# A change to a kernel

A Trainium2 kernel in Tile for eight cores. Each change is traced through the code before it is run; then its result is given, and at the end why.

## The inputs

From the reference program:

~~~python
kernel_name = 'mk_hybrid_d1_jaxref_r8_1bcb6a'
~~~

The reference program's inputs, by name, type and shape, before any split over the cores:

~~~text
L0_attn_a_hidden_states: bfloat16 [4, 512, 256]
L0_attn_a_Wq: bfloat16 [256, 256]
L0_attn_a_bq: bfloat16 [256]
L0_attn_a_Wk: bfloat16 [256, 256]
L0_attn_a_bk: bfloat16 [256]
L0_attn_a_Wv: bfloat16 [256, 256]
L0_attn_a_bv: bfloat16 [256]
L0_attn_a_Wo: bfloat16 [256, 256]
L0_attn_a_bo: bfloat16 [256]
L0_attn_a_latent_keys: bfloat16 [64, 256]
L0_attn_b_Wq: bfloat16 [256, 256]
L0_attn_b_Wk: bfloat16 [256, 256]
L0_attn_b_Wv: bfloat16 [256, 256]
L0_attn_b_Wo: bfloat16 [256, 256]
L0_attn_b_Wg1: bfloat16 [8, 256]
L0_attn_b_Wg2: bfloat16 [256, 8]
L0_attn_b_o_norm_weight: bfloat16 [8]
L0_ffn_Wsh_up: bfloat16 [2, 256, 128]
L0_ffn_Wsh_down: bfloat16 [2, 128, 256]
L0_ffn_Wrt_up: bfloat16 [16, 256, 128]
L0_ffn_Wrt_down: bfloat16 [16, 128, 256]
L0_ffn_W_router: bfloat16 [256, 16]
~~~

## The kernel

This version passes the check below. Lines that stand in the diff are not repeated here, as marked.

~~~python
import math
import numpy as np
import ml_dtypes
import concourse.bass as bass
from concourse import mybir
from concourse.replica_groups import get_cc_xor_peer_info
F32 = mybir.dt.float32
BF16 = mybir.dt.bfloat16
F16 = mybir.dt.float16
ALU = mybir.AluOpType
ACTF = mybir.ActivationFunctionType
AX = mybir.AxisListType
BIG = 1e30
MASK16 = 60000.0
N_EXP = 16
PTW = 768
OFF_A, OFF_B = 64, 576
Q_LO = (0, 64, 128, 192)
def input_shard_spec():
    return {"L0_attn_a_hidden_states": (("core_a", "core_b"), None, None)}
def _parity_tables():
    inv = 1.0 / 10000.0 ** (np.arange(0, 8, 2, dtype=np.float32) / np.float32(8))
    out = np.zeros((2, 128, 128), np.float32)
    r = np.arange(128)
    for p in range(2):
        for t in range(2):
            chunk = 2 * (4 * t + r // 32) + p
            pos = (chunk * 32 + r % 32).astype(np.float32)
            f = pos[:, None] * inv[None, :].astype(np.float32)
            c, s = np.cos(f), np.sin(f)
            sc = np.float32(1.0 / math.sqrt(8))
            out[p, :, 32 + t * 8:32 + t * 8 + 8] = np.concatenate([c, c], 1) * sc
            out[p, :, 48 + t * 8:48 + t * 8 + 8] = np.concatenate([-s, s], 1) * sc
            for n in range(16):
                b, w = n // 4, n % 4
                kc = 2 * (2 * b + w % 2) + (p if w < 2 else 1 - p)
                out[p, :, t * 16 + n] = np.where(kc == chunk, BIG, np.where(kc > chunk, -BIG, 0.0))
        for b in range(4):
            w = r // 32
            kc = 2 * (2 * b + w % 2) + np.where(w < 2, p, 1 - p)
            pos = (kc * 32 + r % 32).astype(np.float32)
            f = pos[:, None] * inv[None, :].astype(np.float32)
            c, s = np.cos(f), np.sin(f)
            out[p, :, 64 + b * 8:64 + b * 8 + 8] = np.concatenate([c, c], 1)
            out[p, :, 96 + b * 8:96 + b * 8 + 8] = np.concatenate([-s, s], 1)
    return out
def _const_tables():
    r = np.arange(128)
    ident = np.eye(128, dtype=np.float32)
    tri = np.where(np.arange(64)[None, :] >= (r % 64)[:, None], 3.0e38, 0.0)
    ind = (r[:, None] // 32 == np.arange(4)[None, :]) / 32.0
    m8 = (r[:, None] // 16 == np.arange(8)[None, :]) * 1.0
    m16 = (r[:, None] // 8 == np.arange(16)[None, :]) * 1.0
    kc = np.zeros((128, 4, 24), np.float32)
    for b in range(4):
        kc[r, b, 4 * b + r // 32] = -MASK16
        kc[:, b, 16] = 256.0
    e0 = np.zeros((128, 128), np.float32)
    e0[0] = 1.0
    rsc = np.where((r % 32 >= 8) & (r % 32 < 24), MASK16, 1.0).astype(np.float32)[:, None]
    t16 = np.concatenate([ident, ind, kc.reshape(128, 96), e0], 1).astype(np.float16)
    tb = np.concatenate([ident, tri, m8, m16], 1).astype(ml_dtypes.bfloat16)
    return t16, tb, rsc
def kernel(tc, ins, outs):
    from contextlib import ExitStack
    nc = tc.nc
    with ExitStack() as es:
        _body(tc, nc, ins, outs[0], es)
def _body(tc, nc, ins, out, es):
    V, S, G, T = nc.vector, nc.scalar, nc.gpsimd, nc.tensor
    W = {k.replace("L0_", ""): v for k, v in ins.items()}
    cpool = es.enter_context(tc.sbuf_pool(name="const", bufs=1))
    wpool = es.enter_context(tc.sbuf_pool(name="work", bufs=2))
    spool = es.enter_context(tc.sbuf_pool(name="small", bufs=4))
    mpool = es.enter_context(tc.sbuf_pool(name="mid", bufs=4))
    psum = es.enter_context(tc.psum_pool(name="psum", bufs=6))
    pacc = es.enter_context(tc.psum_pool(name="pacc", bufs=1))
    def ct(shape, dt=BF16, name=None):
# ... lines 79 to 88 stand in the diff
    for t in range(2):
        nc.sync.dma_start(
# ... lines 91 to 109 stand in the diff
    e0 = t16[:, 228:356]
    def load2(name, eng):
# ... lines 112 to 137 stand in the diff
    wo_b = load2("attn_b_Wo", nc.sync)
    wg1 = ct([8, 256], name="wg1")
# ... lines 140 to 168 stand in the diff
    latT = ct([128, 2, 64], name="latT")
    V.tensor_copy(out=latT[:], in_=pt[:])
    latbd = ct([128, 2, 8, 64], name="latbd")
    for j in range(2):
        V.tensor_tensor(
            out=latbd[:, j],
            in0=latT[:, j].unsqueeze(1).to_broadcast([128, 8, 64]),
# ... lines 176 to 204 stand in the diff
            T.matmul(
                pb[:, u],
                lhsT=latbd[:, j, (kt % 4) * 2:(kt % 4) * 2 + 2, :],
                rhs=woTa[:, j],
                start=True, stop=True,
# ... lines 210 to 368 stand in the diff
        inc0 = bin(peer.peer_dma_mask).count("1")
        cc.remote_dma(
            xpar[:].rearrange("p k t -> p (k t)"), xown[:].rearrange("p k t -> p (k t)"),
# ... lines 372 to 378 stand in the diff
    def rope(pq, dst, cmp, ctl, stl):
        a = wpool.tile([128, 32, 8], F32, name="ra")
        b = wpool.tile([128, 32, 8], F32, name="rb")
        V.tensor_tensor(out=a[:], in0=pq, in1=ctl.unsqueeze(1).to_broadcast([128, 32, 8]), op=ALU.mult)
        V.tensor_tensor(out=b[:, :, 0:4], in0=pq[:, :, 4:8], in1=stl[:, 0:4].unsqueeze(1).to_broadcast([128, 32, 4]), op=ALU.mult)
# ... lines 384 to 403 stand in the diff
            T.matmul(pkv[:], lhsT=xkv[:, k, b], rhs=wkv[:, k], start=(k == 0), stop=(k == 1))
        rope(
            pkv[:, 0:256].rearrange("p (h d) -> p h d", d=8), Kt[:, b, :, 0:8], kc[:, b].rearrange("p (h d) -> p h d", d=8),
            ptab[:, 64 + 8 * b:72 + 8 * b], ptab[:, 96 + 8 * b:104 + 8 * b],
        )
# ... lines 409 to 524 stand in the diff
~~~

## The check

Each version is built for the chip and then run in the instruction-level simulator with its race detector on. The run must end, and the outputs must be finite and agree with the reference within bounds. A version can fail by a data race, a semaphore race, a deadlock, NaN or inf, wrong values, a read of memory that it has not written, or a refusal by the build. The simulator fills memory that was never written with NaN and refuses most reads of bytes that still belong to an earlier tile. Tile gives a tile its slot at its first write; tiles of one tag take their slots in the order in which the code first writes them, while other ready work may be reordered; a deadlock over slots is found when the kernel is built. The race detector takes semaphore waits and drains, with what follows from them, as order. Queue order serves between TensorE's matmuls and transposes, except in the row-tile case below; on another engine it does not order a compute instruction's write after an earlier compute instruction's read, whatever the distance. It also counts as data races, when nothing orders them, two engines on one PSUM bank and 32-partition quadrant, reads included; two matmuls from different row tiles of one tiling mode into one bank and quadrant; and two Pool instructions in which different Q7 cores both read or both write the same 16 partitions, the cores being counted from each operand's start partition. A wait on an engine's compute instruction covers its earlier compute instructions. Most reads of SBUF or PSUM bytes last written under another tensor's name are refused, padding included.

## Change 1, to the kernel above

~~~diff
--- before.py
+++ after.py
@@ -79,10 +79,14 @@
         return cpool.tile(shape, dt, name=name)
     def ps(shape, dt=F32, name="ps"):
         return psum.tile(shape, dt, tag="ps", name=name)
+    prep_n = [0]
+    def ps2(shape, dt=F32, name="psp"):
+        prep_n[0] ^= 1
+        return pacc.tile(shape, dt, tag=f"acc{prep_n[0]}", name=name)
     xown = ct([128, 2, 256], F16, name="xown")
     xpar = ct([128, 2, 256], F16, name="xpar")
     xkv = ct([128, 2, 4, 2, 64], F16, name="xkv")
-    gath = ct([128, 8, 2, 256], name="gath")
+    gath = ct([128, 2, 8, 256], name="gath")
     par = nc.sync.snap(nc.sync.partition_id() % 2)
     xin = ct([128, 2, 256], name="xin")
     xsrc = W["attn_a_hidden_states"][0].rearrange("(t i q s) d -> q t i s d", t=2, i=4, q=2, s=32)
@@ -91,19 +95,16 @@
             out=xin[:, t, :],
             in_=xsrc[bass.ds(par, 1), t].rearrange("q i s d -> (q i) s d"),
         )
-    ptab_d = nc.inline_tensor(_parity_tables(), name="parity_tables")
-    ptab = ct([128, 128], F32, name="ptab")
-    nc.sync.dma_start(out=ptab[:], in_=ptab_d[bass.ds(par, 1)].rearrange("q p f -> (q p) f"))
     t16_np, tb_np, rsc_np = _const_tables()
     tb_d = nc.inline_tensor(tb_np, name="const_bf16")
     t16_d = nc.inline_tensor(t16_np, name="const_f16")
     rsc_d = nc.inline_tensor(rsc_np, name="const_f32")
+    ptab_d = nc.inline_tensor(_parity_tables(), name="parity_tables")
     tb = ct([128, tb_np.shape[1]], name="tb")
-    nc.scalar.dma_start(out=tb[:], in_=tb_d[:])
     t16 = ct([128, t16_np.shape[1]], F16, name="t16")
-    nc.scalar.dma_start(out=t16[:], in_=t16_d[:])
     rsc = ct([128, 1], F32, name="rsc")
-    nc.scalar.dma_start(out=rsc[:], in_=rsc_d[:])
+    ptab = ct([128, 128], F32, name="ptab")
+    lat = ct([64, 256], name="lat")
     ident, tri, m8, m16 = tb[:, 0:128], tb[:, 128:192], tb[:, 192:200], tb[:, 200:216]
     ident16, ind = t16[:, 0:128], t16[:, 128:132]
     kconst = t16[:, 132:228].rearrange("p (b c) -> p b c", b=4)
@@ -112,26 +113,23 @@
         t = ct([128, 2, 256], name="w_" + name)
         eng.dma_start(out=t[:], in_=W[name].rearrange("(t p) f -> p t f", p=128))
         return t
-    lat = ct([64, 256], name="lat")
+    nc.scalar.dma_start(out=tb[:], in_=tb_d[:])
     nc.scalar.dma_start(out=lat[:], in_=W["attn_a_latent_keys"][:, :])
     wq_a = load2("attn_a_Wq", nc.scalar)
+    nc.scalar.dma_start(out=t16[:], in_=t16_d[:])
+    bqv = ct([128, 2, 2], name="bqv")
+    nc.scalar.dma_start(out=bqv[:, 0, :], in_=W["attn_a_bq"].rearrange("(t p) -> p t", p=128))
     wo_a = load2("attn_a_Wo", nc.scalar)
     wv_a = load2("attn_a_Wv", nc.scalar)
-    bqv = ct([128, 2, 2], name="bqv")
-    nc.scalar.dma_start(out=bqv[:, 0, :], in_=W["attn_a_bq"].rearrange("(t p) -> p t", p=128))
-    nc.scalar.dma_start(out=bqv[:, 1, :], in_=W["attn_a_bv"].rearrange("(t p) -> p t", p=128))
+    nc.sync.dma_start(out=bqv[:, 1, :], in_=W["attn_a_bv"].rearrange("(t p) -> p t", p=128))
     bo = ct([1, 256], name="bo")
-    nc.scalar.dma_start(out=bo[:], in_=W["attn_a_bo"].rearrange("(o f) -> o f", o=1))
+    nc.sync.dma_start(out=bo[:], in_=W["attn_a_bo"].rearrange("(o f) -> o f", o=1))
     wr = ct([128, 2, 16], name="wr")
     nc.sync.dma_start(out=wr[:], in_=W["ffn_W_router"].rearrange("(p k) e -> p k e", k=2))
     wup = ct([128, 18, 2, 128], name="wup")
     wdn = ct([128, 18, 256], name="wdn")
     nc.sync.dma_start(out=wup[:, 0:2], in_=W["ffn_Wsh_up"].rearrange("e (p k) d -> p e k d", k=2))
     nc.sync.dma_start(out=wdn[:, 0:2], in_=W["ffn_Wsh_down"].rearrange("e p h -> p e h"))
-    for q in range(2):
-        sl = slice(8 * q, 8 * q + 8)
-        nc.sync.dma_start(out=wup[:, 2 + 8 * q:10 + 8 * q], in_=W["ffn_Wrt_up"][sl].rearrange("e (p k) d -> p e k d", k=2))
-        nc.sync.dma_start(out=wdn[:, 2 + 8 * q:10 + 8 * q], in_=W["ffn_Wrt_down"][sl].rearrange("e p h -> p e h"))
     wq_b = load2("attn_b_Wq", nc.sync)
     wk_b = load2("attn_b_Wk", nc.sync)
     wv_b = load2("attn_b_Wv", nc.sync)
@@ -140,29 +138,49 @@
     nc.sync.dma_start(out=wg1[:], in_=W["attn_b_Wg1"][:, :])
     wg2 = ct([128, 2, 8], name="wg2")
     nc.sync.dma_start(out=wg2[:], in_=W["attn_b_Wg2"].rearrange("(t p) r -> p t r", p=128))
+    for q in range(2):
+        sl = slice(8 * q, 8 * q + 8)
+        nc.sync.dma_start(out=wup[:, 2 + 8 * q:10 + 8 * q], in_=W["ffn_Wrt_up"][sl].rearrange("e (p k) d -> p e k d", k=2))
+        nc.sync.dma_start(out=wdn[:, 2 + 8 * q:10 + 8 * q], in_=W["ffn_Wrt_down"][sl].rearrange("e p h -> p e h"))
+    nc.sync.dma_start(out=rsc[:], in_=rsc_d[:])
+    nc.sync.dma_start(out=ptab[:], in_=ptab_d[bass.ds(par, 1)].rearrange("q p f -> (q p) f"))
     onorm = ct([128, 8], name="onorm")
     nc.sync.dma_start(out=onorm[:], in_=W["attn_b_o_norm_weight"][:].partition_broadcast(128))
-    mhalf = ct([128, 32], F32, name="mhalf")
-    G.memset(mhalf[:], -0.5)
-    G.memset(gath[:], 0.0)
-    sel = ct([128, 16, 128], F16, name="sel")
-    G.tensor_copy(out=sel[:], in_=ident16[:, 0:16].unsqueeze(2).to_broadcast([128, 16, 128]))
+    cc = es.enter_context(tc.collective(replica_groups=[list(range(8))], shared_outs=[xpar[:], gath[:]], sems=3))
+    mhalf = ct([128, 1], F32, name="mhalf")
+    V.memset(mhalf[:], -0.5)
     rows = ct([128, 1280], F16, name="rows")
-    G.memset(rows[:], 0.0)
+    V.memset(rows[:], 0.0)
     gpad = ct([128, 2, 128], F16, name="gpad")
-    G.memset(gpad[:], 0.0)
+    V.memset(gpad[:], 0.0)
     Qt = ct([128, 2, 32, 32], F16, name="Qt")
-    G.memset(Qt[:], 0.0)
-    Kt = ct([128, 4, 32, 32], F16, name="Kt")
-    for b in range(4):
-        G.tensor_copy(out=Kt[:, b, :, 8:32], in_=kconst[:, b].unsqueeze(1).to_broadcast([128, 32, 24]))
+    V.memset(Qt[:], 0.0)
+    PT = ct([128, 32, PTW], name="PT")
+    V.memset(PT[:, :, 0:64], 0.0)
+    V.memset(PT[:, :, 512:576], 0.0)
     Vt = ct([128, 4, 32, 9], name="Vt")
-    G.memset(Vt[:, :, :, 8:9], 1.0)
-    PT = ct([128, 32, PTW], name="PT")
-    G.memset(PT[:, :, 0:64], 0.0)
-    G.memset(PT[:, :, 512:576], 0.0)
+    V.memset(Vt[:, :, :, 8:9], 1.0)
     def kslice(ap, k):
         return ap.rearrange("p (c k) -> p k c", k=2)[:, k]
+    def ln_tile(src, t, dsts):
+        st = spool.tile([128, 6], F32, name="st")
+        mv = spool.tile([128, 2], F32, name="mv")
+        V.bn_stats(out=st[:], in_=src[:, t])
+        V.bn_aggr(out=mv[:], in_=st[:])
+        rs = spool.tile([128, 1], F32, name="rs")
+        V.tensor_scalar(out=rs[:], in0=mv[:, 1:2], scalar1=1e-5, scalar2=None, op0=ALU.add)
+        G.tensor_tensor(out=rs[:], in0=rs[:], in1=mhalf[:], op=ALU.pow)
+        xn = wpool.tile([128, 256], F16, name="xn")
+        V.tensor_scalar(
+            out=xn[:], in0=src[:, t], scalar1=mv[:, 0:1], scalar2=rs[:], op0=ALU.subtract, op1=ALU.mult
+        )
+        px = ps([128, 2, 128], F16)
+        for k in range(2):
+            T.transpose(px[:, k], kslice(xn[:], k), ident16)
+        for eng, dst in dsts(px):
+            (S.copy if eng == "S" else V.tensor_copy)(out=dst[0], in_=dst[1])
+    def tcols(t):
+        return slice(t * 128, (t + 1) * 128)
     pt = ps([128, 2, 64], BF16)
     for j in range(2):
         T.transpose(pt[:, j], lat[:, j * 128:(j + 1) * 128], ident[0:64, 0:64])
@@ -176,29 +194,33 @@
             in1=m8.unsqueeze(2).to_broadcast([128, 8, 64]),
             op=ALU.mult,
         )
+    x1 = ct([128, 2, 256], F32, name="x1")
+    xnT = ct([128, 2, 256], F16, name="xnT1")
+    for t in range(2):
+        ln_tile(xin, t, lambda px: [("V", (xnT[:, :, tcols(t)], px[:]))])
     amat = ct([128, 2, 1024], F16, name="amat")
-    for k in range(2):
-        for j in range(2):
+    for j in range(2):
+        for k in range(2):
             pa = ps([128, 512])
             T.matmul(pa[:], lhsT=kslice(wq_a[:, j], k), rhs=latbd[:, j], start=True, stop=True)
             S.activation(amat[:, k, j * 512:(j + 1) * 512], pa[:], ACTF.Copy, scale=0.25)
     for j in range(2):
         pc = ps([1, 512])
         T.matmul(pc[:], lhsT=bqv[:, 0, j:j + 1], rhs=latbd[:, j], start=True, stop=True)
-        V.tensor_scalar(out=rows[0:1, j * 512:(j + 1) * 512], in0=pc[:], scalar1=0.25, scalar2=None, op0=ALU.mult)
-    def transpose_w(w, name, strided):
-        pw = ps([128, 2, 256], BF16)
+        S.activation(rows[0:1, j * 512:(j + 1) * 512], pc[:], ACTF.Copy, scale=0.25)
+    def transpose_w(w, strided):
+        pw = ps2([128, 2, 256], BF16)
         for a in range(2):
             for o in range(2):
                 src = kslice(w[:, o], a) if strided else w[:, o, a * 128:(a + 1) * 128]
                 T.transpose(pw[:, a, o * 128:(o + 1) * 128], src, ident)
         return pw
-    pw = transpose_w(wo_a, "woTa", False)
+    pw = transpose_w(wo_a, False)
     woTa = ct([128, 2, 256], name="woTa")
-    V.tensor_copy(out=woTa[:], in_=pw[:])
+    S.copy(out=woTa[:], in_=pw[:])
     bmat = ct([128, 8, 256], F16, name="bmat")
     for kk in range(4):
-        pb = ps([128, 2, 256])
+        pb = ps2([128, 2, 256])
         for u in range(2):
             kt = 2 * kk + u
             j = kt // 4
@@ -210,159 +232,152 @@
             )
         S.copy(out=bmat[:, 2 * kk:2 * kk + 2], in_=pb[:])
     cmat = ct([128, 2, 256], F16, name="cmat")
-    pcm = ps([128, 2, 256])
+    pcm = ps2([128, 2, 256])
     for k in range(2):
         for j in range(2):
             T.matmul(pcm[:, k], lhsT=kslice(wv_a[:, j], k), rhs=woTa[:, j], start=(j == 0), stop=(j == 1))
-    V.tensor_copy(out=cmat[:], in_=pcm[:])
-    pbr = ps([1, 256])
+    S.copy(out=cmat[:], in_=pcm[:])
+    pbr = ps2([1, 256])
     for j in range(2):
         T.matmul(pbr[:], lhsT=bqv[:, 1, j:j + 1], rhs=woTa[:, j], start=(j == 0), stop=(j == 1))
     V.tensor_tensor(out=rows[0:1, 1024:1280], in0=pbr[:], in1=bo[:], op=ALU.add)
-    def layernorm_T(src, dst):
-        st = spool.tile([128, 2, 6], F32, name="st")
-        mv = spool.tile([128, 2, 2], F32, name="mv")
-        for t in range(2):
-            V.bn_stats(out=st[:, t], in_=src[:, t])
-            V.bn_aggr(out=mv[:, t], in_=st[:, t])
-        ve = spool.tile([128, 2], F32, name="ve")
-        rs = spool.tile([128, 2], F32, name="rs")
-        V.tensor_scalar(out=ve[:], in0=mv[:, :, 1], scalar1=1e-5, scalar2=None, op0=ALU.add)
-        G.tensor_tensor(out=rs[:], in0=ve[:], in1=mhalf[:, 0:2], op=ALU.pow)
-        xn = wpool.tile([128, 2, 256], F16, name="xn")
-        for t in range(2):
-            V.tensor_scalar(
-                out=xn[:, t], in0=src[:, t], scalar1=mv[:, t, 0:1], scalar2=rs[:, t:t + 1],
-                op0=ALU.subtract, op1=ALU.mult,
-            )
-        px = ps([128, 2, 256], F16)
-        for t in range(2):
-            for k in range(2):
-                T.transpose(px[:, k, t * 128:(t + 1) * 128], kslice(xn[:, t], k), ident16)
-        V.tensor_copy(out=dst, in_=px[:])
-    x1 = ct([128, 2, 256], F32, name="x1")
-    xnT = ct([128, 2, 256], F16, name="xnT1")
-    layernorm_T(xin, xnT[:])
-    for t in range(2):
-        tsl = slice(t * 128, (t + 1) * 128)
-        w01 = wpool.tile([128, 16, 64], F16, name="w01")
-        ex = wpool.tile([128, 16, 64], F16, name="ex")
-        v8 = spool.tile([128, 16, 8], F32, name="v8")
-        d4 = spool.tile([128, 16, 4], F32, name="d4")
-        e4 = spool.tile([128, 16, 4], F32, name="e4")
-        s4 = spool.tile([128, 16], F32, name="s4")
-        nmx = spool.tile([128, 16], F32, name="nmx")
-        pls = []
-        for hh in range(2):
-            pl = ps([128, 8, 64])
-            pls.append(pl)
-            for k in range(2):
-                T.matmul(pl[:], lhsT=xnT[:, k, tsl], rhs=amat[:, k, hh * 512:(hh + 1) * 512], start=(k == 0), stop=False)
-            T.matmul(pl[:], lhsT=e0, rhs=rows[:, hh * 512:(hh + 1) * 512], start=False, stop=True)
-            for h in range(8):
-                V.max(out=v8[:, hh * 8 + h], in_=pl[:, h])
-            hsl = slice(hh * 8, hh * 8 + 8)
-            V.tensor_scalar(out=nmx[:, hsl], in0=v8[:, hsl, 0], scalar1=-1.0, scalar2=None, op0=ALU.mult)
-            for h in range(8):
-                S.activation(ex[:, hh * 8 + h], pl[:, h], ACTF.Exp, bias=nmx[:, hh * 8 + h:hh * 8 + h + 1])
-            V.tensor_tensor(
-                out=w01[:, hsl], in0=pl[:], in1=v8[:, hsl, 3:4].to_broadcast([128, 8, 64]), op=ALU.is_ge
-            )
-        V.tensor_tensor(
-            out=d4[:], in0=v8[:, :, 0:4], in1=nmx[:].unsqueeze(2).to_broadcast([128, 16, 4]), op=ALU.add
-        )
-        S.activation(e4[:], d4[:], ACTF.Exp)
-        V.tensor_reduce(out=s4[:], in_=e4[:], axis=AX.X, op=ALU.add)
-        V.reciprocal(out=s4[:], in_=s4[:])
-        G.tensor_tensor(out=ex[:], in0=ex[:], in1=s4[:].unsqueeze(2).to_broadcast([128, 16, 64]), op=ALU.mult)
-        V.tensor_tensor(out=ex[:], in0=ex[:], in1=w01[:], op=ALU.mult)
+    w01 = [ct([128, 16, 64], F16, name=f"w01_{t}") for t in range(2)]
+    exs = [ct([128, 16, 64], F16, name=f"ex_{t}") for t in range(2)]
+    v8 = ct([128, 2, 16, 8], F32, name="v8")
+    units = [(t, hh) for t in range(2) for hh in range(2)]
+    pls = {}
+    for t, hh in units:
+        pl = ps([128, 8, 64])
+        pls[t, hh] = pl
+        for k in range(2):
+            T.matmul(pl[:], lhsT=xnT[:, k, tcols(t)], rhs=amat[:, k, hh * 512:(hh + 1) * 512], start=(k == 0), stop=False)
+        T.matmul(pl[:], lhsT=e0, rhs=rows[:, hh * 512:(hh + 1) * 512], start=False, stop=True)
+    for t, hh in units:
+        pl = pls[t, hh]
+        hsl = slice(hh * 8, hh * 8 + 8)
+        for h in range(8):
+            V.max(out=v8[:, t, hh * 8 + h], in_=pl[:, h])
+        vv = v8[:, t, hsl]
+        d4 = spool.tile([128, 8, 4], F32, name="d4")
+        s4 = spool.tile([128, 8], F32, name="s4")
+        nb = spool.tile([128, 8], F32, name="nb")
+        V.tensor_tensor(out=d4[:], in0=vv[:, :, 0:4], in1=vv[:, :, 0:1].to_broadcast([128, 8, 4]), op=ALU.subtract)
+        S.activation(d4[:], d4[:], ACTF.Exp)
+        V.tensor_reduce(out=s4[:], in_=d4[:], axis=AX.X, op=ALU.add)
+        S.activation(s4[:], s4[:], ACTF.Ln)
+        V.scalar_tensor_tensor(out=nb[:], in0=s4[:], scalar=-1.0, in1=vv[:, :, 0], op0=ALU.mult, op1=ALU.subtract)
+        V.tensor_tensor(out=w01[t][:, hsl], in0=pl[:], in1=vv[:, :, 3:4].to_broadcast([128, 8, 64]), op=ALU.is_ge)
+        for h in range(8):
+            S.activation(exs[t][:, hh * 8 + h], pl[:, h], ACTF.Exp, bias=nb[:, h:h + 1])
+        V.tensor_tensor(out=exs[t][:, hsl], in0=exs[t][:, hsl], in1=w01[t][:, hsl], op=ALU.mult)
+    for t in range(2):
         wT = wpool.tile([128, 8, 128], F16, name="wT")
         for q in range(2):
             pq = ps([128, 4, 128], F16)
             for u in range(4):
-                T.transpose(pq[:, u], ex[:, (4 * q + u) * 2:(4 * q + u) * 2 + 2, :], ident16)
+                T.transpose(pq[:, u], exs[t][:, (4 * q + u) * 2:(4 * q + u) * 2 + 2, :], ident16)
             if q == 0:
                 S.copy(out=wT[:, 0:4], in_=pq[:])
             else:
                 V.tensor_copy(out=wT[:, 4:8], in_=pq[:])
         po = ps([128, 256])
         for k in range(2):
-            T.matmul(po[:], lhsT=xnT[:, k, tsl], rhs=cmat[:, k], start=(k == 0), stop=False)
+            T.matmul(po[:], lhsT=xnT[:, k, tcols(t)], rhs=cmat[:, k], start=(k == 0), stop=False)
         T.matmul(po[:], lhsT=e0, rhs=rows[:, 1024:1280], start=False, stop=False)
         for kt in range(8):
             T.matmul(po[:], lhsT=wT[:, kt], rhs=bmat[:, kt], start=False, stop=(kt == 7))
         V.tensor_tensor(out=x1[:, t], in0=po[:], in1=xin[:, t], op=ALU.add)
+    sel = ct([128, 16, 128], F16, name="sel")
+    G.tensor_copy(out=sel[:], in_=ident16[:, 0:16].unsqueeze(2).to_broadcast([128, 16, 128]))
     wqg = ct([128, 2, 512], name="wqg")
     wkv = ct([128, 2, 512], name="wkv")
-    for w, dst, nm in ((wq_b, wqg[:, :, 0:256], "q"), (wk_b, wkv[:, :, 0:256], "k"), (wv_b, wkv[:, :, 256:512], "v")):
-        pw = transpose_w(w, nm, True)
-        V.tensor_copy(out=dst, in_=pw[:])
-    pw = transpose_w(wo_b, "o", False)
+    for w, dst in ((wq_b, wqg[:, :, 0:256]), (wk_b, wkv[:, :, 0:256]), (wv_b, wkv[:, :, 256:512])):
+        pw = transpose_w(w, True)
+        S.copy(out=dst, in_=pw[:])
+    pw = transpose_w(wo_b, False)
     woTb = ct([128, 2, 256], name="woTb")
-    V.tensor_copy(out=woTb[:], in_=pw[:])
-    pg = ps([8, 256], BF16)
+    S.copy(out=woTb[:], in_=pw[:])
+    pg = ps2([8, 256], BF16)
     for o in range(2):
         T.transpose(pg[:, o * 128:(o + 1) * 128], wg2[:, o], ident)
     wg2T = ct([8, 256], name="wg2T")
-    V.tensor_copy(out=wg2T[:], in_=pg[:])
-    pg2 = ps([128, 2, 256])
+    S.copy(out=wg2T[:], in_=pg[:])
+    pg2 = ps2([128, 2, 256])
     for k in range(2):
         T.matmul(pg2[:, k], lhsT=kslice(wg1[:], k), rhs=wg2T[:], start=True, stop=True)
-    V.tensor_copy(out=wqg[:, :, 256:512], in_=pg2[:])
+    S.copy(out=wqg[:, :, 256:512], in_=pg2[:])
     def ffn(src, emit):
         xT = wpool.tile([128, 2, 256], F16, name="xT")
-        layernorm_T(src, xT[:])
-        pr = ps([128, 2, 16])
-        for t in range(2):
-            for k in range(2):
-                T.matmul(pr[:, t], lhsT=xT[:, k, t * 128:(t + 1) * 128], rhs=wr[:, k], start=(k == 0), stop=(k == 1))
+        pr = None
         r8 = spool.tile([128, 2, 8], F32, name="r8")
         rn = spool.tile([128, 2], F32, name="rn")
         rsum = spool.tile([128, 2], F32, name="rsum")
         re = spool.tile([128, 2, 16], F32, name="re")
+        pg = None
+        gT = wpool.tile([128, 256], F16, name="gT")
         for t in range(2):
-            V.max(out=r8[:, t], in_=pr[:, t])
-        V.tensor_scalar(out=rn[:], in0=r8[:, :, 0], scalar1=-1.0, scalar2=None, op0=ALU.mult)
-        for t in range(2):
-            S.activation(re[:, t], pr[:, t], ACTF.Exp, bias=rn[:, t:t + 1], accum_out=rsum[:, t:t + 1])
-        V.reciprocal(out=rsum[:], in_=rsum[:])
-        for t in range(2):
+            ln_tile(src, t, lambda px: [("V", (xT[:, :, tcols(t)], px[:]))])
+            pr = ps([128, 16])
+            for k in range(2):
+                T.matmul(pr[:], lhsT=xT[:, k, tcols(t)], rhs=wr[:, k], start=(k == 0), stop=(k == 1))
+            V.max(out=r8[:, t], in_=pr[:])
+            V.tensor_scalar(out=rn[:, t:t + 1], in0=r8[:, t, 0:1], scalar1=-1.0, scalar2=None, op0=ALU.mult)
+            S.activation(re[:, t], pr[:], ACTF.Exp, bias=rn[:, t:t + 1], accum_out=rsum[:, t:t + 1])
+            V.reciprocal(out=rsum[:, t:t + 1], in_=rsum[:, t:t + 1])
             V.scalar_tensor_tensor(
-                out=re[:, t], in0=pr[:, t], scalar=r8[:, t, 1:2], in1=re[:, t], op0=ALU.is_ge, op1=ALU.mult
+                out=re[:, t], in0=pr[:], scalar=r8[:, t, 1:2], in1=re[:, t], op0=ALU.is_ge, op1=ALU.mult
             )
             V.tensor_scalar(out=gpad[:, t, 0:16], in0=re[:, t], scalar1=rsum[:, t:t + 1], scalar2=None, op0=ALU.mult)
-        pg = ps([128, 256], F16)
-        for t in range(2):
-            T.transpose(pg[:, t * 128:(t + 1) * 128], gpad[:, t], ident16)
-        gT = wpool.tile([128, 256], F16, name="gT")
-        V.tensor_copy(out=gT[:], in_=pg[:])
+            pg = ps([128, 128], F16)
+            T.transpose(pg[:], gpad[:, t], ident16)
+            V.tensor_copy(out=gT[:, tcols(t)], in_=pg[:])
         acc = [pacc.tile([128, 256], F32, tag=f"acc{t}", name=f"acc{t}") for t in range(2)]
-        for pr_i in range(9):
+        mids = [None] * 9
+        pus = [None] * 9
+        def up(i):
             pu = ps([128, 2, 256])
             for u in range(2):
-                e = 2 * pr_i + u
                 for k in range(2):
-                    T.matmul(pu[:, u], lhsT=wup[:, e, k], rhs=xT[:, k], start=(k == 0), stop=(k == 1))
+                    T.matmul(pu[:, u], lhsT=wup[:, 2 * i + u, k], rhs=xT[:, k], start=(k == 0), stop=(k == 1))
             mid = mpool.tile([128, 2, 256], BF16, name="mid")
             S.activation(mid[:], pu[:], ACTF.Gelu)
-            if pr_i > 0:
-                pb = ps([128, 2, 256])
-                for u in range(2):
-                    T.matmul(pb[:, u], lhsT=sel[:, 2 * pr_i + u - 2], rhs=gT[:], start=True, stop=True)
-                mid2 = mpool.tile([128, 2, 256], BF16, name="mid2")
-                V.tensor_tensor(out=mid2[:], in0=mid[:], in1=pb[:], op=ALU.mult)
-                mid = mid2
-            for u in range(2):
-                e = 2 * pr_i + u
-                for t in range(2):
-                    T.matmul(acc[t][:], lhsT=mid[:, u, t * 128:(t + 1) * 128], rhs=wdn[:, e], start=(e == 0), stop=(e == 17))
-        for t in range(2):
-            emit(t, acc[t])
+            mids[i] = mid
+        def gate(i):
+            pb = ps([128, 2, 256])
+            for u in range(2):
+                T.matmul(pb[:, u], lhsT=sel[:, 2 * i + u - 2], rhs=gT[:], start=True, stop=True)
+            mid2 = cpool.tile([128, 2, 256], BF16, tag=f"mid2_{i}", name=f"mid2_{i}")
+            V.tensor_tensor(out=mid2[:], in0=mids[i][:], in1=pb[:], op=ALU.mult)
+            mids[i] = mid2
+        def down(i, t):
+            for u in range(2):
+                e = 2 * i + u
+                T.matmul(acc[t][:], lhsT=mids[i][:, u, tcols(t)], rhs=wdn[:, e], start=(e == 0), stop=(e == 17))
+        up(0)
+        up(1)
+        down(0, 0)
+        for i in range(2, 9):
+            up(i)
+            gate(i - 1)
+            if i > 2:
+                down(i - 2, 0)
+        gate(8)
+        down(7, 0)
+        down(8, 0)
+        emit(0, acc[0])
+        for i in range(9):
+            down(i, 1)
+        emit(1, acc[1])
     x2 = ct([128, 2, 256], F32, name="x2")
     ffn(x1, lambda t, a: V.tensor_tensor(out=x2[:, t], in0=a[:], in1=x1[:, t], op=ALU.add))
-    layernorm_T(x2, xown[:])
-    G.tensor_copy(out=xkv[:, :, :, 0], in_=xown[:].rearrange("p k (b s) -> p k b s", b=4))
-    cc = es.enter_context(tc.collective(replica_groups=[list(range(8))], shared_outs=[xpar[:], gath[:]], sems=3))
+    Kt = ct([128, 4, 32, 32], F16, name="Kt")
+    for b in range(4):
+        G.tensor_copy(out=Kt[:, b, :, 8:32], in_=kconst[:, b].unsqueeze(1).to_broadcast([128, 32, 24]))
+    for t in range(2):
+        ln_tile(x2, t, lambda px: [
+            ("V", (xown[:, :, tcols(t)], px[:])),
+            ("S", (xkv[:, :, 2 * t:2 * t + 2, 0], px[:].rearrange("p k (b s) -> p k b s", b=2))),
+        ])
     inc0 = 16
     for arm in tc.SwitchCoreId([mybir.EngineType.Pool], n=256):
         peer = get_cc_xor_peer_info(arm.logical, 1, node_id_4=arm.node_id_4)
@@ -372,7 +387,6 @@
             remote_sem=cc.sems[0], pid=peer.peer_pid, routing_id=peer.peer_routing_id, dma_engine_mask=peer.peer_dma_mask,
         )
     cc.wait_inc(cc.sems[0], inc0, acquire=[xpar[:]])
-    V.tensor_copy(out=xkv[:, :, :, 1], in_=xpar[:].rearrange("p k (b s) -> p k b s", b=4))
     qc = ct([128, 2, 256], F16, name="qc")
     kc = ct([128, 4, 256], F16, name="kc")
     sig = ct([128, 2, 256], F32, name="sig")
@@ -384,20 +398,24 @@
         V.tensor_tensor(out=b[:, :, 4:8], in0=pq[:, :, 0:4], in1=stl[:, 4:8].unsqueeze(1).to_broadcast([128, 32, 4]), op=ALU.mult)
         V.tensor_tensor(out=cmp, in0=a[:], in1=b[:], op=ALU.add)
         G.tensor_copy(out=dst, in_=cmp)
+    pqc = None
+    qTc = ct([128, 2, 256], F16, name="qTc")
     for t in range(2):
         pqg = ps([128, 512])
         for k in range(2):
-            T.matmul(pqg[:], lhsT=xown[:, k, t * 128:(t + 1) * 128], rhs=wqg[:, k], start=(k == 0), stop=(k == 1))
+            T.matmul(pqg[:], lhsT=xown[:, k, tcols(t)], rhs=wqg[:, k], start=(k == 0), stop=(k == 1))
         rope(
             pqg[:, 0:256].rearrange("p (h d) -> p h d", d=8), Qt[:, t, :, 0:8], qc[:, t].rearrange("p (h d) -> p h d", d=8),
             ptab[:, 32 + 8 * t:40 + 8 * t], ptab[:, 48 + 8 * t:56 + 8 * t],
         )
-        S.activation(sig[:, t], pqg[:, 256:512], ACTF.Tanh, scale=0.5)
-        V.scalar_tensor_tensor(
-            out=sig[:, t].rearrange("p (h d) -> p h d", d=8), in0=sig[:, t].rearrange("p (h d) -> p h d", d=8),
-            scalar=1.0, in1=onorm[:].unsqueeze(1).to_broadcast([128, 32, 8]), op0=ALU.add, op1=ALU.mult,
-        )
-    pkm = ps([128, 2, 16])
+        S.activation(sig[:, t], pqg[:, 256:512], ACTF.Exp, scale=-1.0)
+        pqc = ps([128, 2, 128], F16)
+        for f in range(2):
+            T.transpose(pqc[:, f], qc[:, t, 128 * f:128 * f + 128], ident16)
+        S.copy(out=qTc[:, :, tcols(t)], in_=pqc[:])
+    V.tensor_copy(out=xkv[:, :, :, 1], in_=xpar[:].rearrange("p k (b s) -> p k b s", b=4))
+    kbd = ct([128, 2, 16, 16], F16, name="kbd")
+    pkm = pacc.tile([128, 2, 16], F32, tag="acc0", name="pkm")
     for b in range(4):
         pkv = ps([128, 512])
         for k in range(2):
@@ -409,116 +427,145 @@
         S.copy(out=Vt[:, b, :, 0:8], in_=pkv[:, 256:512].rearrange("p (h d) -> p h d", d=8))
         for f in range(2):
             T.matmul(pkm[:, f, 4 * b:4 * b + 4], lhsT=kc[:, b, 128 * f:128 * f + 128], rhs=ind, start=True, stop=True)
-    kbd = ct([128, 2, 16, 16], F16, name="kbd")
     for f in range(2):
         V.tensor_tensor(
             out=kbd[:, f], in0=pkm[:, f].unsqueeze(1).to_broadcast([128, 16, 16]),
             in1=m16.unsqueeze(2).to_broadcast([128, 16, 16]), op=ALU.mult,
         )
-    pqc = ps([128, 2, 256], F16)
-    for t in range(2):
-        for f in range(2):
-            T.transpose(pqc[:, f, t * 128:(t + 1) * 128], qc[:, t, 128 * f:128 * f + 128], ident16)
-    qTc = ct([128, 2, 256], F16, name="qTc")
-    S.copy(out=qTc[:], in_=pqc[:])
-    gts = []
-    for t in range(2):
-        pgt = ps([128, 32, 16])
-        for f in range(2):
-            T.matmul(pgt[:, 16 * f:16 * f + 16], lhsT=qTc[:, f, t * 128:(t + 1) * 128], rhs=kbd[:, f], start=True, stop=True)
-        gt = ct([128, 32, 16], F32, name=f"gt{t}")
-        V.tensor_tensor(
-            out=gt[:], in0=pgt[:], in1=ptab[:, 16 * t:16 * t + 16].unsqueeze(1).to_broadcast([128, 32, 16]), op=ALU.add
-        )
-        gts.append(gt)
-    po = [pacc.tile([128, 32, 9], F32, tag=f"acc{t}", name=f"po{t}") for t in range(2)]
+    V.tensor_scalar(out=sig[:], in0=sig[:], scalar1=1.0, scalar2=None, op0=ALU.add)
+    V.reciprocal(out=sig[:], in_=sig[:])
+    G.tensor_tensor(
+        out=sig[:].rearrange("p t (h d) -> p (t h) d", d=8), in0=sig[:].rearrange("p t (h d) -> p (t h) d", d=8),
+        in1=onorm[:].unsqueeze(1).to_broadcast([128, 64, 8]), op=ALU.mult,
+    )
     KT = ct([128, 8, 512], F16, name="KT")
     QT = ct([128, 8, 256], F16, name="QT")
-    for g in range(8):
+    g8 = ct([128, 2, 32, 8], F32, name="g8")
+    thr = ct([128, 2, 32], F32, name="thr")
+    pgts = []
+    gts = []
+    for f in range(2):
+        hf = slice(16 * f, 16 * f + 16)
+        for t in range(2):
+            pgt = ps([128, 16, 16])
+            T.matmul(pgt[:], lhsT=qTc[:, f, tcols(t)], rhs=kbd[:, f], start=True, stop=True)
+            gt = wpool.tile([128, 16, 16], F32, name="gt")
+            V.tensor_tensor(
+                out=gt[:], in0=pgt[:], in1=ptab[:, 16 * t:16 * t + 16].unsqueeze(1).to_broadcast([128, 16, 16]), op=ALU.add
+            )
+            for h in range(16):
+                V.max(out=g8[:, t, 16 * f + h], in_=gt[:, h])
+            V.tensor_scalar(out=thr[:, t, hf], in0=g8[:, t, hf, 3], scalar1=-1e29, scalar2=None, op0=ALU.max)
+            V.tensor_tensor(
+                out=Qt[:, t, hf, 8:24], in0=gt[:], in1=thr[:, t, hf].unsqueeze(2).to_broadcast([128, 16, 16]), op=ALU.is_lt
+            )
+    po = [pacc.tile([128, 32, 9], F32, tag=f"acc{t}", name=f"po{t}") for t in range(2)]
+    def qk(g):
+        hs = slice(4 * g, 4 * g + 4)
         pk = ps([128, 512], F16)
         for b in range(4):
-            T.transpose(pk[:, b * 128:(b + 1) * 128], Kt[:, b, 4 * g:4 * g + 4, :], ident16)
-        V.tensor_copy(out=KT[:, g], in_=pk[:])
-    g8 = ct([128, 2, 32, 8], F32, name="g8")
-    fin = ct([128, 2, 256], F16, name="fin")
-    for g in range(8):
-        hs = slice(4 * g, 4 * g + 4)
-        for t in range(2):
-            for h in range(4 * g, 4 * g + 4):
-                V.max(out=g8[:, t, h], in_=gts[t][:, h])
-            thr = spool.tile([128, 4], F32, name="thr")
-            V.tensor_scalar(out=thr[:], in0=g8[:, t, hs, 3], scalar1=-1e29, scalar2=None, op0=ALU.max)
-            V.tensor_tensor(
-                out=Qt[:, t, hs, 8:24], in0=gts[t][:, hs], in1=thr[:].unsqueeze(2).to_broadcast([128, 4, 16]), op=ALU.is_lt
-            )
+            T.transpose(pk[:, b * 128:(b + 1) * 128], Kt[:, b, hs, :], ident16)
+        (S.copy if g < 2 else V.tensor_copy)(out=KT[:, g], in_=pk[:])
         pq = ps([128, 256], F16)
         for t in range(2):
-            T.transpose(pq[:, t * 128:(t + 1) * 128], Qt[:, t, hs, :], ident16)
+            T.transpose(pq[:, tcols(t)], Qt[:, t, hs, :], ident16)
         V.tensor_scalar(out=QT[:, g], in0=pq[:], scalar1=rsc[:], scalar2=None, op0=ALU.mult)
-        for j in range(4):
-            h = 4 * g + j
-            r = slice(32 * j, 32 * j + 32)
-            sa = ps([128, 448])
-            T.matmul(sa[:, 0:192], lhsT=KT[r, g, 128:256], rhs=QT[r, g, 64:256], start=True, stop=True)
-            T.matmul(sa[:, 192:448], lhsT=KT[r, g, 0:128], rhs=QT[r, g, 0:256], start=True, stop=True)
-            S.activation(PT[:, h, 64:512], sa[:], ACTF.Exp)
-            sb = ps([128, 192])
-            T.matmul(sb[:, 0:64], lhsT=KT[r, g, 384:512], rhs=QT[r, g, 192:256], start=True, stop=True)
-            T.matmul(sb[:, 64:192], lhsT=KT[r, g, 256:384], rhs=QT[r, g, 128:256], start=True, stop=True)
-            S.activation(PT[:, h, 576:768], sb[:], ACTF.Exp)
-            for o in (64, 256, 576, 640):
+    def scores(p):
+        g, j = 2 * (p // 2), 2 * (p % 2)
+        rr = [slice(32 * (j + u), 32 * (j + u) + 32) for u in range(2)]
+        sa = {(v, u): ps([128, 448], name="sa") for v in range(2) for u in range(2)}
+        sb = [ps([128, 2, 192], name="sb") for u in range(2)]
+        def mm(dst, v, u, k0, q0):
+            T.matmul(dst, lhsT=KT[rr[u], g + v, k0:k0 + 128], rhs=QT[rr[u], g + v, q0:256], start=True, stop=True)
+        for v in range(2):
+            for u in range(2):
+                mm(sa[v, u][:, 192:448], v, u, 0, 0)
+            for u in range(2):
+                mm(sa[v, u][:, 0:192], v, u, 128, 64)
+            for u in range(2):
+                S.activation(PT[:, 4 * (g + v) + j + u, 64:512], sa[v, u][:], ACTF.Exp)
+        for v in range(2):
+            for u in range(2):
+                mm(sb[u][:, v, 64:192], v, u, 256, 128)
+            for u in range(2):
+                mm(sb[u][:, v, 0:64], v, u, 384, 192)
+        for u in range(2):
+            h0 = 4 * g + j + u
+            hs = slice(h0, h0 + 5, 4)
+            S.activation(PT[:, hs, 576:768], sb[u][:], ACTF.Exp)
+            w1 = PT[0:64, hs, 64:448].rearrange("p h (a c) -> p h a c", a=2)[:, :, :, 0:64]
+            w2 = PT[0:64, hs, 576:704].rearrange("p h (a c) -> p h a c", a=2)
+            for w in (w1, w2):
                 V.tensor_tensor(
-                    out=PT[0:64, h, o:o + 64], in0=PT[0:64, h, o:o + 64], in1=tri[0:64], op=ALU.min
+                    out=w, in0=w, in1=tri[0:64].unsqueeze(1).unsqueeze(1).to_broadcast([64, 2, 2, 64]), op=ALU.min
                 )
+    def pv(p):
+        g, j = 2 * (p // 2), 2 * (p % 2)
+        for h in (4 * g + j, 4 * g + j + 1, 4 * g + j + 4, 4 * g + j + 5):
             for t, o, b, st, sp in (
                 (0, 0, 1, True, False), (0, 256, 0, False, True),
                 (1, 128, 1, True, False), (1, 384, 0, False, False), (1, 512, 3, False, False), (1, 640, 2, False, True),
             ):
                 T.matmul(po[t][:, h], lhsT=PT[:, h, o:o + 128], rhs=Vt[:, b, h], start=st, stop=sp)
+    fin = ct([128, 2, 256], F16, name="fin")
+    finT = ct([128, 2, 256], F16, name="finT")
+    def epilogue(f, t):
+        hf = slice(16 * f, 16 * f + 16)
+        fs = slice(128 * f, 128 * f + 128)
+        sq = wpool.tile([128, 16, 9], F32, name="sq")
+        S.activation(sq[:], po[t][:, hf], ACTF.Square)
+        ms = spool.tile([128, 16], F32, name="ms")
+        V.tensor_reduce(out=ms[:], in_=sq[:, :, 0:8], axis=AX.X, op=ALU.add)
+        V.scalar_tensor_tensor(out=ms[:], in0=sq[:, :, 8], scalar=8e-6, in1=ms[:], op0=ALU.mult, op1=ALU.add)
+        S.activation(ms[:], ms[:], ACTF.Ln, scale=0.125)
+        S.activation(ms[:], ms[:], ACTF.Exp, scale=-0.5)
+        on = wpool.tile([128, 16, 8], F32, name="on")
+        V.tensor_tensor(out=on[:], in0=po[t][:, hf, 0:8], in1=ms[:].unsqueeze(2).to_broadcast([128, 16, 8]), op=ALU.mult)
+        V.tensor_tensor(out=fin[:, t, fs], in0=on[:].rearrange("p h d -> p (h d)"), in1=sig[:, t, fs], op=ALU.mult)
+        pf = ps([128, 128], F16)
+        T.transpose(pf[:], fin[:, t, fs], ident16)
+        V.tensor_copy(out=finT[:, f, tcols(t)], in_=pf[:])
+    qk(0)
+    qk(1)
+    for p in range(8):
+        scores(p)
+        if p % 2 == 0 and p < 6:
+            qk(p + 2)
+            qk(p + 3)
+        if p >= 1:
+            pv(p - 1)
+        if p == 5:
+            epilogue(0, 0)
+            epilogue(0, 1)
+    pv(7)
     x3 = ct([128, 2, 256], F32, name="x3")
-    finT = ct([128, 2, 256], F16, name="finT")
-    for t in range(2):
-        rsum = spool.tile([128, 32], F32, name="orsum")
-        V.reciprocal(out=rsum[:], in_=po[t][:, :, 8])
-        on = wpool.tile([128, 32, 8], F32, name="on")
-        V.tensor_tensor(out=on[:], in0=po[t][:, :, 0:8], in1=rsum[:].unsqueeze(2).to_broadcast([128, 32, 8]), op=ALU.mult)
-        sq = wpool.tile([128, 32, 8], F32, name="sq")
-        V.tensor_tensor(out=sq[:], in0=on[:], in1=on[:], op=ALU.mult)
-        ms = spool.tile([128, 32], F32, name="ms")
-        V.tensor_reduce(out=ms[:], in_=sq[:], axis=AX.X, op=ALU.add)
-        V.tensor_scalar(out=ms[:], in0=ms[:], scalar1=0.125, scalar2=1e-6, op0=ALU.mult, op1=ALU.add)
-        G.tensor_tensor(out=ms[:], in0=ms[:], in1=mhalf[:], op=ALU.pow)
-        V.tensor_tensor(out=on[:], in0=on[:], in1=ms[:].unsqueeze(2).to_broadcast([128, 32, 8]), op=ALU.mult)
-        V.scalar_tensor_tensor(
-            out=fin[:, t], in0=on[:].rearrange("p h d -> p (h d)"), scalar=0.5, in1=sig[:, t], op0=ALU.mult, op1=ALU.mult
-        )
-        pf = ps([128, 2, 128], F16)
-        for f in range(2):
-            T.transpose(pf[:, f], fin[:, t, f * 128:(f + 1) * 128], ident16)
-        S.copy(out=finT[:, :, t * 128:(t + 1) * 128], in_=pf[:])
+    for t in range(2):
+        epilogue(1, t)
         pw = ps([128, 256])
         for f in range(2):
-            T.matmul(pw[:], lhsT=finT[:, f, t * 128:(t + 1) * 128], rhs=woTb[:, f], start=(f == 0), stop=(f == 1))
+            T.matmul(pw[:], lhsT=finT[:, f, tcols(t)], rhs=woTb[:, f], start=(f == 0), stop=(f == 1))
         V.tensor_tensor(out=x3[:, t], in0=pw[:], in1=x2[:, t], op=ALU.add)
     x4 = ct([128, 2, 256], name="x4")
-    ffn(x3, lambda t, a: V.tensor_tensor(out=x4[:, t], in0=a[:], in1=x3[:, t], op=ALU.add))
-    for arm in tc.SwitchCoreId([mybir.EngineType.Pool], n=256):
-        me = arm.logical % 8
-        if me:
-            peer = get_cc_xor_peer_info(arm.logical, me, node_id_4=arm.node_id_4)
-            cc.remote_dma(
-                gath[:, me].rearrange("p t d -> p (t d)"), x4[:].rearrange("p t d -> p (t d)"),
-                remote_sem=cc.sems[1], pid=peer.peer_pid, routing_id=peer.peer_routing_id, dma_engine_mask=peer.peer_dma_mask,
-            )
-        else:
-            n = 0
-            for r in range(1, 8):
-                p = get_cc_xor_peer_info(arm.logical + r, r, node_id_4=arm.node_id_4)
-                n += bin(p.peer_dma_mask).count("1")
-            cc.wait_inc(cc.sems[1], n, acquire=[gath[:]])
+    def emit2(t, a):
+        V.tensor_tensor(out=x4[:, t], in0=a[:], in1=x3[:, t], op=ALU.add)
+        for arm in tc.SwitchCoreId([mybir.EngineType.Pool], n=256):
+            me = arm.logical % 8
+            if me:
+                peer = get_cc_xor_peer_info(arm.logical, me, node_id_4=arm.node_id_4)
+                cc.remote_dma(
+                    gath[:, t, me], x4[:, t],
+                    remote_sem=cc.sems[1 + t], pid=peer.peer_pid, routing_id=peer.peer_routing_id,
+                    dma_engine_mask=peer.peer_dma_mask,
+                )
+            else:
+                n = 0
+                for r in range(1, 8):
+                    p = get_cc_xor_peer_info(arm.logical + r, r, node_id_4=arm.node_id_4)
+                    n += bin(p.peer_dma_mask).count("1")
+                cc.wait_inc(cc.sems[1 + t], n, acquire=[gath[:, t]])
+    ffn(x3, emit2)
     ov = out.rearrange("b (t i q s) d -> b q t i s d", t=2, i=4, q=2, s=32)
     for t in range(2):
         nc.sync.dma_start(out=ov[0, 0, t], in_=x4[:, t])
-    for r in range(1, 8):
-        for t in range(2):
-            (nc.sync if r % 2 else nc.scalar).dma_start(out=ov[r // 2, r % 2, t], in_=gath[:, r, t])
+        for r in range(1, 8):
+            (nc.sync if r % 2 else nc.scalar).dma_start(out=ov[r // 2, r % 2, t], in_=gath[:, t, r])
~~~

### Trace

1. The hunks in order.
- `ps2` adds rotating tiles on `acc0`/`acc1` of `pacc`. `gath` becomes `[128, 2, 8, 256]`.
- Constant and weight DMAs are reordered over the sync and scalar queues.
- The memsets move from Pool to Vector, `G.memset(gath[:], 0.0)` disappears, and `tc.collective` opens early.
- `ln_tile` handles one 128-token half at a time. Preparation products from `wo_a` on use `ps2`.
- First attention: four `pl` tiles, with normalisation through `Ln`.
- `ffn`: `up`/`gate`/`down`, with `mid2_i` in `cpool`, and acc1 run after `emit(0)`.
- Second attention: `pkm` on acc0, per-half gating, `qk`/`scores`/`pv`/`epilogue`.
- `emit2`: a transfer per half on `cc.sems[1 + t]`; the output DMAs index `gath[:, t, r]`.

2. PSUM banks. The pool `psum` has 6 and `pacc` has two tags of one buffer, so 8 in all. `ps2` toggles first to 1: wo_a takes acc1; the four `pb` take acc0, acc1, acc0, acc1; `pcm` acc0; `pbr` acc1. Later wq, wk, wv, wo, `pg`, `pg2` take acc0, acc1, acc0, acc1, acc0, acc1. Each is evacuated by the instruction that follows, so nothing is held. Then come the ffn accumulators, `pkm`, `po`, and the second accumulators, each after its predecessor's last reader. This closes.

3. First attention. Four `pl` tiles live together fit in six slots. `nb = -ln(s4) - max`, so `exp(pl + nb)` equals the former exponent divided by the sum; `d4[0]` is 0, so `s4 >= 1` and the logarithm is finite. `rows` is zeroed by `V.memset(rows[:], 0.0)` before S and V fill row 0, and `e0` has only its row 0 set. The values agree.

4. `ffn` slots. Does `mids[0]` block tag `mid`, with four buffers? It is held until `down(0, 1)`, behind every other `up`. Tiles 1 to 8 share the other three slots, each freed by `gate(i)`. At i=2, tiles 0, 1, 2 are live and `gate(1)` frees 1; at i=5, tiles 0, 4, 5 are live; at i=8, 0, 7, 8. Slots come from a free pool at first write, so three suffice. The down order for t=0 is 0, then 1 to 6 at i=3 to 8, then 7 and 8. `start` is at e=0 and `stop` at e=17. `mid2_i` is reused by the second call only after the first call's `down(i, 1)`.

5. `scores`. Four `sa` plus two `sb` fit in six slots, each written in creation order. Do row tiles share a bank? `sa[v, u]` receives only `rr[u]`, and `sb[u]` receives both v values from the same `rr[u]`, so neither mixes rows. Reused slots pass through a Scalar or Vector reader first. For p=7, g=6 and j=2; h0 reaches 27 and `slice(27, 32, 4)` gives 27 and 31. w1 covers offsets 64 and 256, w2 covers 576 and 640: the former four. Shapes `[64, 2, 2, 64]` have three free dimensions.

6. `pv` and `epilogue`. Heads for p=0 are 0, 1, 4, 5; for p=3 they are 10, 11, 14, 15. At p=5 `pv(4)` has been issued, so heads 0 to 15 of both `po` are complete before `epilogue(0, t)`. A later `start=True` in that bank clears bits, not data, as the Trainium skill's PSUM page states; every head's group runs to its end before the next head starts. Reads of `po` against matmuls in one bank are serialised by the same-tensor bank tracking. No race.

7. Epilogue arithmetic. `ms` is the sum of squares plus 8e-6 times the squared denominator, scaled by 0.125, then `exp(-0.5 ln)`. This is RMS normalisation with the denominator cancelled. `sig` is now `1 / (1 + exp(-z))`, and the removed 0.5 belonged to the tanh form. Consistent.

8. Gating. `gt` has two slots; each pass reads it through `V.max` and `is_lt` before the slot returns. `Qt[..., 8:24]` is written for all heads before `qk(0)`, and channels 0 to 7 by `rope`. `kbd` reads a finished `pkm`. Closed.

9. Layer-norm fan-out. For x2, `px` is read by V and S, in one bank; this is one tile, so the two are serialised. Target `xkv[:, :, 2 * t:2 * t + 2, 0]` is `[128, 2, 2, 64]`, matching the rearranged `px`. The V copy of `xpar` fills index 1 after the wait. Lambdas are called within their own loop trip, so t is right.

10. The gather semaphores. For t=0 the seven peers of core 0 increment `cc.sems[1]`, for t=1 `cc.sems[2]`; each wait asks for the full sum n, and `sems=3` covers index 2. Core 0's Pool waits in `emit2` at t=0, but peers never wait on core 0 there, and the remaining `down(i, 1)` work needs no Pool instruction. No hang.

11. Who writes `gath` before it is read? In the passing kernel, `G.memset(gath[:], 0.0)` wrote it on every core. Now no printed line does so locally. The transfers are `cc.remote_dma(gath[:, t, me], x4[:, t], ...)` under `if me:`, with peer mask `me`; core 5 writes slot 5 on core 5 xor 5 = 0. Thus only core 0's copy is filled, slots 1 to 7, for both t.

12. The reads are not inside a switch: `(nc.sync if r % 2 else nc.scalar).dma_start(out=ov[r // 2, r % 2, t], in_=gath[:, t, r])` runs on all eight cores. On core 0, every r from 1 to 7 was delivered and waited for. On core 1, `gath[:, 0, 1]` is read although nobody wrote core 1's copy. Does `shared_outs=[xpar[:], gath[:]]` close this? It names buffers; no printed line shows it writing bytes. `xpar` differs, since every core receives its pair partner's write.

13. Consequence. On cores 1 to 7 these DMAs copy never-written SBUF, filled with NaN, into their own `out`. The check names a read of unwritten memory as a failure. If that is not tested on a DMA, NaN stands in seven cores' outputs; those formerly held zeros in foreign shards, so agreement can have been judged on core 0 alone, where all is right.

14. Weighing. The arithmetic, slots, banks and semaphores close. The one defect is the lost initialisation of `gath` on the non-receiving cores, met on every schedule. The forecast is a read of never-written memory at the output DMAs of cores 1 to 7, with a pass as the serious rival should only core 0's result be inspected.

Verdict before the run: it reads memory that it has not written, or goes out of bounds (chance of passing: 45 in 100).

### Result

The version read memory that it had not written, or went out of bounds.

~~~text
concourse.bass_interp.WorkerFailure: Worker process crashed during simulation: 2 (exit code 1), 3 (exit code 1), 4 (exit code 1), 5 (exit code 1), 6 (exit code 1), 7 (exit code 1), 8 (exit code 1)
Worker 2 raised RuntimeError: Attempt to read data for sbuf tensor gath_115 (id: 9) accessed memory that's uninitialized
(The other workers' errors are in this exception's `raised`, and on stderr.)
~~~

## Trying a fix

Steps 11 and 12 found this fault. The message names gath (`gath_115`, id 9) and workers 2 to 8, seven of eight, which fits cores 1 to 7 if workers count from 1. The repair restores the deleted memset ahead of the now early `tc.collective`, which shares `gath` with the senders.

~~~diff
--- before.py
+++ after.py
@@ -147,4 +147,5 @@
     onorm = ct([128, 8], name="onorm")
     nc.sync.dma_start(out=onorm[:], in_=W["attn_b_o_norm_weight"][:].partition_broadcast(128))
+    G.memset(gath[:], 0.0)
     cc = es.enter_context(tc.collective(replica_groups=[list(range(8))], shared_outs=[xpar[:], gath[:]], sems=3))
     mhalf = ct([128, 1], F32, name="mhalf")
~~~

Every slot of `gath` is zeroed on every core before the output DMAs read it, and core 0's slots 1 to 7 are then overwritten by the transfers. The new risk is a race between the memset and a peer's write; placing it before the collective opens keeps the passing kernel's order. No space is added. A second fault behind the crash, in values or banks, remains possible, but the trace's slot and semaphore counts hold, so a pass is likely. Chance of passing: 84 in 100.

The patched version passed the check.

The run confirms that one memset ahead of the collective removes the refused reads, and that nothing else printed fails the check; the patched version was not run on a chip. The patch cures the fault. It puts this fill back on Pool, while the change moved its other fills to Vector; a Vector memset at the same place would be another mend, and so might reads of `gath` on core 0 alone, untested here.

## Why change 1 failed

The rule that decides the case comes from the check: most reads of bytes that this core's memory never received are refused, a DMA's, as here, too. Before the change, `G.memset(gath[:], 0.0)` on every core protected the output loop, which every core executes although only core 0 is sent slots 1 to 7.

The restored fill adds no needed value on core 0, where slots 1 to 7 are all delivered and slot 0 is never read. The other cores now store zeros in foreign shards, and the check accepts them. On a chip the read would fetch stale bytes into the same places and core 0's result would not depend on them; cores 1 to 7 would store those bytes where the patched version stores zeros. For core 0's result the checker alone objects (not run).

The trace in hindsight. The forecast was right. Steps 11 and 12 decided it. Step 10 is false in "Core 0's Pool waits in `emit2` at t=0": by default `cc.wait_inc` executes nothing and holds no engine; later accesses to `gath[:, t]` wait for the count. Its finding of no hang survives, and the patched version passed. The failing run settles the doubt in step 13 over whether a DMA's read is tested, and step 12's question on `shared_outs`: naming `gath[:]` there writes nothing the checker counts. The recounted slots, heads and toggles in steps 2, 4, 5 and 6 hold.

To carry over. When a change drops the initial fill of a buffer that remote sends complete, list for each core which slots are delivered to it, and compare that with the reads which every core executes.
